# A change to a kernel

A Trainium2 kernel in raw Bass. Each change is traced through the code before it is run; then its result is given, and at the end why.

## The inputs

From the reference program:

~~~python
kernel_name = 'mk_gnn_resnorm_d4_gnn_r16_5b4d64'
~~~

The reference program's inputs, by name, type and shape:

~~~text
x: float32 [3125, 256]
src: int32 [100000]
dst: int32 [100000]
edge_attr_4: float32 [100000, 4]
edge_attr_8: float32 [100000, 8]
edge_weight: float32 [100000]
node_vec: float32 [3125]
L0_gnn_Wq: float32 [256, 256]
L0_gnn_bq: float32 [256]
L0_gnn_Wk: float32 [256, 256]
L0_gnn_bk: float32 [256]
L0_gnn_Wv: float32 [256, 256]
L0_gnn_bv: float32 [256]
L0_gnn_Wt: float32 [2, 8]
L0_gnn_bt: float32 [8]
L0_gnn_Wo: float32 [256, 256]
L0_gnn_bo: float32 [256]
L1_gnn_w1_s: float32 [64, 64]
L1_gnn_w1_v: float32 [64, 64]
L1_gnn_wsc_s: float32 [64, 64]
L1_gnn_wsc_v: float32 [64, 64]
L1_gnn_w2_s: float32 [128, 64]
L1_gnn_w2_v: float32 [128, 64]
L1_gnn_fc_w1: float32 [8, 64]
L1_gnn_fc_w2: float32 [64, 64]
L1_gnn_fc_w3: float32 [64, 256]
L1_gnn_g_s: float32 [64]
L1_gnn_g_v: float32 [64]
L2_gnn_Wq: float32 [256, 256]
L2_gnn_bq: float32 [256]
L2_gnn_Wk: float32 [256, 256]
L2_gnn_bk: float32 [256]
L2_gnn_Wv: float32 [256, 256]
L2_gnn_bv: float32 [256]
L2_gnn_Wo: float32 [256, 256]
L2_gnn_bo: float32 [256]
L3_gnn_W1: float32 [256, 256]
L3_gnn_b1: float32 [256]
L3_gnn_W2: float32 [256, 256]
L3_gnn_b2: float32 [256]
~~~

## The kernel

This version passes the check below. Parts that the changes do not touch are left out, as marked.

~~~python
from contextlib import ExitStack
import numpy as np
import concourse.bass as bass
from concourse import mybir
F32 = mybir.dt.float32
I32 = mybir.dt.int32
BF16 = mybir.dt.bfloat16
ALU = mybir.AluOpType
ACT = mybir.ActivationFunctionType
AX = mybir.AxisListType
P = 128
N_NODES = 3125
N_EDGES = 100000
D = 256
# ... lines 15 to 18 left out
MUL = 64
# ... lines 20 to 23 left out
NB = NT + 1
# ... lines 25 to 31 left out
NMA = NM + 6
# ... lines 33 to 35 left out
class Macro:
    def __init__(self, i, off, before=0, per=U):
        self.i, self.off, self.before, self.per = i, off, before, per
        self.u, self.v = off % per, off % 2
    def done(self, lag=0):
        return self.i * self.per + (self.off + 1 + CREDIT - lag + self.before)
    def turns(self, n, lag=0):
        return self.i * n + ((self.off // self.per + 1 - lag) * n + self.before // self.per * n)
    def index(self):
        return self.i * self.per + self.off
class Chain:
    def __init__(self, engine, sem):
        self.e, self.sem, self.n, self.i, self.per, self.at = engine, sem, 0, 0, 0, 0
# ... lines 49 to 52 left out
    def wait(self, n=None):
        self.e.wait_ge(self.sem, self.i * self.per + (self.n if n is None else n))
    def enter(self, i, per):
        self.i, self.per, self.at = i, per, self.n
    def leave(self, times):
        assert self.n - self.at == self.per, (self.n - self.at, self.per)
# ... lines 59 to 64 left out
def gnn_kernel(nc, io, out):
    ctx = ExitStack()
    with ctx:
# ... lines 68 to 85 left out
        x_sb = sb("x_sb", [P, NB, D])
        qz = sb("qz", [P, NB, D])
# ... lines 88 to 96 left out
        big = sb("big", [P, 4 * Q * D])
        work = sb("work", [P, 2432])
        tri = work[:, 0:P]
        small = sb("small", [P, 640])
# ... lines 101 to 103 left out
        ps = ctx.enter_context(nc.psum_tensor("ps", [P, 8, 512], F32))
# ... lines 105 to 111 left out
        V = nc.vector
        A = nc.scalar
        G = nc.gpsimd
# ... lines 115 to 128 left out
        def scratch(cols, dt=F32, shape=None):
            at = FREE["at"]
            FREE["at"] += cols
            assert FREE["at"] <= NB * (AC + D), FREE["at"]
# ... lines 133 to 143 left out
        many = qz[:, :, :].rearrange("p a b -> p (a b)")
        in_bucket = [(many[:, b * HE:(b + 1) * HE] if b < 16 else big[:, (b - 16) * HE:(b - 15) * HE]).bitcast(BF16)
# ... lines 146 to 148 left out
        assert (NMA * ME // P) % FR == 0
# ... lines 150 to 157 left out
        tot = small[0:NB, 0:1]
        tot_i = small[0:NB, 1:2].bitcast(I32)
        mac = small[0:NB, 2:3]
        offs = small[0:NB, 3:4]
        inc = small[0:1, 32:32 + NB]
        weigh = small[0:96, 320:333].bitcast(BF16)
        strip = small[:, 336:362].bitcast(BF16)
        tri_in = small[0:NB, 64:64 + NB]
        ring = small[:, 256:256 + 2 * 8 * WD]
        pring = small[:, 304:320].bitcast(I32)
        RH = 8
        jcmp = oh[0:1, :, :, :].rearrange("p a b c -> p (a b c)")
        def consts_vector(e):
            c = vchain(e)
            c(V.memset(x_sb[:, NT - 1:NB, :], 0.0))
# ... lines 173 to 188 left out
        def consts_sync(e):
# ... lines 190 to 195 left out
            e.dma_start(x_sb[:, 0:NT - 1, :],
                        x_in[0:(NT - 1) * P, :].rearrange("(j p) d -> p j d", p=P)).then_inc(S("s_x"), 16)
            e.dma_start(x_sb[0:LAST, NT - 1, :], x_in[(NT - 1) * P:N_NODES, :]).then_inc(S("s_x"), 16)
# ... lines 199 to 203 left out
        def consts_gpsimd(e):
            G.iota(iota[:, :], [[1, P]], base=0, channel_multiplier=0,
                   allow_small_or_imprecise_dtypes=True).then_inc(S("s_iota"), 1)
            G.iota(iota26[:, :], [[1, NB]], base=0, channel_multiplier=0,
                   allow_small_or_imprecise_dtypes=True).then_inc(S("s_iota"), 1)
            G.iota(pcol[:, :], [[1, 1]], base=0, channel_multiplier=1,
                   allow_small_or_imprecise_dtypes=True).then_inc(S("s_iota"), 1)
            G.iota(jcmp[:, 0:NMA], [[1, NMA]], base=0, channel_multiplier=0,
                   allow_small_or_imprecise_dtypes=True).then_inc(S("s_iota"), 1)
            G.memset(room[:, 0:FR * (WD + WS)], 0.0).then_inc(S("s_fillv"), 1)
            e.wait_ge(S("s_fillv"), 1)
            for w, k in ((WD, "d"), (WS, "s")):
                G.memset(fills[k].rearrange("p (r w) -> p r w", w=w)[:, :, 1:2], -1.0).then_inc(S("s_fillv"), 1)
        phase(sync=consts_sync, vector=consts_vector, gpsimd=consts_gpsimd)
        def sort(k):
# ... lines 219 to 232 left out
            def place(e):
# ... lines 234 to 295 left out
                wide = oh_wide[:, 0:NMA * NB].rearrange("p (m b) -> p m b", b=NB)
                e.wait_ge(S("s_fill"), 16 * 2 * FILLS)
                c(V.tensor_tensor(wide, bcast(jcmp[:, 0:NMA], 2, [1, NMA, NB]),
                                  bcast(inc, 1, [1, NMA, NB]), ALU.is_ge))
                c.wait()
                c(V.tensor_reduce(jf, wide, AX.X, ALU.add))
# ... lines 302 to 323 left out
        def write_by_dst():
# ... lines 325 to 328 left out
            def fill_ring(e):
                e.wait_ge(S("s_pos_d"), 1)
                def turn(i, at_i):
                    for h in range(2):
                        if at_i is not None:
                            e.wait_ge(slot_of[h], at_i * (16 * RH) + 16 * RH)
                        at = i * (2 * RH) + h * RH
                        for w, col in parts:
# ... lines 337 to 339 left out
                            A.activation(o, col[:, bass.ds(at, RH)], ACT.Copy).then_inc(S("s_ring_d"), 1)
                        A.activation(pring[:, h * RH:(h + 1) * RH], pos_i[:, bass.ds(at, RH)], ACT.Copy)\
                            .then_inc(S("s_ring_d"), 1)
                turn(0, None)
                with e.Fori(0, EC // (2 * RH) - 1) as i:
                    turn(i + 1, i)
            def scatter(e):
                per = len(parts) + 1
                e.wait_ge(S("s_fill"), 16 * 2 * FILLS)
                with e.Fori(0, EC // (2 * RH)) as i:
# ... lines 350 to 360 left out
        def write_by_src():
# ... lines 362 to 365 left out
            assert per_round * (rounds_ + 1) == EC and min(size) > 0 and begin[U] == per_round
# ... lines 367 to 373 left out
            def attrs(e, at, g):
                e.dma_start(rr[:, of(g), :], io["edge_attrs"][:, bass.ds(at, size[g]), :]).then_inc(came[g], 16)
            def fill(e, at, g):
                for w in range(2):
                    A.activation(rr[:, of(g), w], by_src[:, w, bass.ds(at, size[g])], ACT.Copy)
                A.activation(pr[:, of(g)], by_src[:, 2, bass.ds(at, size[g])].bitcast(I32), ACT.Copy)\
# ... lines 380 to 415 left out
        def first_projection():
            s_w, s_go, s_qz = sem("p0_w"), sem("p0_go"), sem("p0_qz")
            s_turn, s_xt, s_mm, s_kv = sem("p0_turn"), sem("p0_xt"), sem("p0_mm"), sem("p0_kv")
            s_out = [sem(f"p0_out{u}") for u in range(2)]
            w = wts[:, :].rearrange("p (c n) -> p c n", c=2)
            xt = work[:, 1024:2048].rearrange("p (u c) -> p u c", u=2)
            kv = big[:, 0:1024].rearrange("p (u c) -> p u c", u=2)
            table = kv0.rearrange("(j p) c -> j p c", p=P)
            def sync(e):
                for n, x in enumerate("qkv"):
# ... lines 426 to 429 left out
                for j in range(NB):
                    e.wait_ge(s_kv, j + 1)
                    e.dma_start(table[j], kv[:, j % 2, :]).then_inc(s_out[j % 2], 16)
                for u in range(2):
                    e.wait_ge(s_out[u], 16 * (NB // 2))
            def tensor(e):
                e.wait_ge(s_go, 1)
                e.wait_ge(s_w, 16 * 6)
                def turn(j):
                    if j >= 2:
                        e.wait_ge(s_xt, j - 1)
                    for c in range(2):
                        last = T.transpose(ps[:, j % 2, c * P:(c + 1) * P], x_sb[:, j, c * P:(c + 1) * P], ident[:, :])
# ... lines 443 to 457 left out
            def vector(e):
# ... lines 459 to 468 left out
                for j in range(NB):
# ... lines 470 to 472 left out
                    if j >= 2:
                        e.wait_ge(s_out[j % 2], 16 * (j // 2))
                    V.tensor_tensor(qz[:, j, :], ps[:, 2 + 2 * (j % 2), 0:D], rows[:, 0:D], ALU.add).then_inc(s_qz, 1)
# ... lines 476 to 496 left out
        def prepare_first(e):
            c = vchain(e)
            tp = rows[:, 64:64 + 3 * NB // 2].bitcast(BF16).rearrange("p (j t) -> p j t", t=3)
            left = small[:, 0:NB]
# ... lines 501 to 524 left out
        stage = big[:, 0:1024].rearrange("p (u c) -> p u c", u=2)
        def stages(tag, *names, credit=CREDIT):
            made = {}
            for n in names:
                made[n] = sem(f"{tag}_{n}")
                credits.append((made[n], credit))
            return made
        def row_bcast(src):
            return src.partition_broadcast(P)
        tile_sems = stages("tile", "copy", "turn", "xt", "mm", "evac")
        s_w = sem("tile_w")
        s_out = [sem(f"tile_out{u}") for u in range(2)]
        credits += [(one, 1) for one in s_out]
        s_ready = sem("tile_ready")
        rounds = {"all": 0, "out": 0, "loads": 0}
        def project(tag, n_chunks, zin, loads, groups, evac, out_dma=None, prepare=None, prep_ws=None,
                    stage_in=None, finish=None):
            s, before = tile_sems, NB * rounds["all"]
            kept = NB * rounds["out"]
            rounds["all"] += 1
            rounds["out"] += out_dma is not None
            ready = rounds["all"]
            rounds["loads"] += 16 * len(loads)
            loaded = rounds["loads"]
            wide = n_chunks * P
            def load(e):
                for dst_ap, src_ap in loads:
                    e.dma_start(dst_ap, src_ap).then_inc(s_w, 16)
                if out_dma is not None:
                    with e.Fori(0, NB // 2) as i:
                        for u in range(2):
                            m = Macro(i, u, before, 2)
                            at = e.snap(m.index())
                            e.wait_ge(s["evac"], m.done())
                            out_dma(e, at, stage[:, u, :]).then_inc(s_out[u], 16)
                    for u in range(2):
                        e.wait_ge(s_out[u], 8 * (NB + kept) + 1)
            def copies(e):
                e.wait_ge(s_ready, ready)
                with e.Fori(0, NB // 2) as i:
                    for u in range(2):
                        m = Macro(i, u, before, 2)
                        e.wait_ge(s["turn"], m.done(2))
                        to = xs[:, u, 0:wide]
                        if stage_in:
                            last = stage_in(bass.ds(m.index(), 1), to)
                        else:
                            last = G.tensor_copy(to, zin[:, bass.ds(m.index(), 1), 0:wide])
# ... lines 573 to 579 left out
            def products(e, m):
                e.wait_ge(s["xt"], m.done())
                e.wait_ge(s["evac"], m.done(2))
                for b, c0, c1, terms in groups:
                    for n, (c, w) in enumerate(terms):
                        last = T.matmul(ps[:, 2 + 2 * m.u + b, c0:c1], xt[:, m.u, c * P:(c + 1) * P], w,
                                        start=(n == 0), stop=(n == len(terms) - 1))
                last.then_inc(s["mm"], 1)
            def tensor(e):
                e.wait_ge(s_w, loaded)
                e.wait_ge(s_ready, ready)
                turn(e, Macro(0, 0, before, 2))
                with e.Fori(0, NB // 2 - 1) as i:
                    for u in range(2):
                        turn(e, Macro(i, u + 1, before, 2))
                        products(e, Macro(i, u, before, 2))
                end = NB // 2 - 1
                turn(e, Macro(end, 1, before, 2))
                products(e, Macro(end, 0, before, 2))
                products(e, Macro(end, 1, before, 2))
            def scalar(e):
                with e.Fori(0, NB // 2) as i:
                    for u in range(2):
                        m = Macro(i, u, before, 2)
                        e.wait_ge(s["turn"], m.done())
                        e.wait_ge(s["mm"], m.done(2))
                        A.activation(xt[:, u, 0:wide], ps[:, u, 0:wide], ACT.Copy).then_inc(s["xt"], 1)
            def vector(e):
                c = vchain(e)
                if prepare:
                    prepare(e, c)
                e.wait_ge(s_w, loaded)
                if prep_ws:
                    prep_ws(e, c)
                c.wait()
                e.sem_inc(s_ready, 1)
                start = c.n
                with e.Fori(0, NB // 2) as i:
                    for u in range(2):
                        c.n = start + u * (finish[0] if finish else 0)
                        if finish:
                            c.enter(i, 2 * finish[0])
                        m = Macro(i, u, before, 2)
                        e.wait_ge(s["mm"], m.done())
                        if out_dma is not None:
# ... lines 625 to 631 stand in the diff
                if finish:
                    c.i, c.per, c.n = 0, 0, start + NB * finish[0]
            phase(sync=load, gpsimd=copies, tensor=tensor, scalar=scalar, vector=vector)
        def store_rows(table, width):
            def go(e, m, src):
                t = table.rearrange("(j p) c -> j p c", p=P)
                return e.dma_start(t[bass.ds(m, 1)].rearrange("a p c -> p (a c)"), src[:, 0:width])
            return go
        junk = acc_raw[:, :, 0:D]
        def rstd(e, c, s_act, n, stat, scale, tmp):
            c(V.tensor_scalar(tmp, stat, scale, LN_EPS, ALU.mult, ALU.add))
            c.wait()
            e.sem_inc(s_act[0], 1)
            e.wait_ge(s_act[1], n)
# ... lines 646 to 652 stand in the diff
            mv = big[:, 2304:2304 + 2 * NB].rearrange("p (j k) -> p j k", k=2)
            todo = list(roots) + [tmp]
            base = roots_done[0]
            roots_done[0] += len(todo)
            def vector(e):
                c = vchain(e)
                n = base
# ... lines 660 to 668 stand in the diff
                rstd(e, c, s_act, n + 1, mv[:, :, 1], 1.0, tmp)
                for j in range(NB):
                    c(V.tensor_scalar(x_sb[:, j, :], x_sb[:, j, :], mv[:, j, 0:1], mv[:, j, 1:2],
                                      ALU.subtract, ALU.mult))
                c.wait()
                if after:
                    after(e, c)
            def scalar(e):
                for n, t in enumerate(todo):
                    e.wait_ge(s_act[0], base + n + 1)
                    A.activation(t, t, ACT.Sqrt).then_inc(s_act[1], 1)
            return vector, scalar
        s_gather = [sem(f"gathered{u}") for u in range(2 * U)]
        rounds_gathered = [0] * (2 * U)
        def gathers(slots, macros):
            before = list(rounds_gathered)
            for m in range(macros):
                rounds_gathered[m % slots] += 16 * Q
            return before
        def all_landed(e, totals):
            for u, n in enumerate(totals):
                if n:
                    e.wait_ge(s_gather[u], n)
        def macro_loops(ahead, first, body, after=None, start=0, side=None):
            def go(e):
# ... lines 694 to 699 left out
                with e.Fori(0, NM // U) as i:
# ... lines 701 to 706 left out
                if after:
                    after(e)
            return go
        iota4 = bcast(iota[:, :], 1, [P, Q, P])
        def attention(L, k, table):
            timed = L == 0
            only = ("ln", "mt", "dg", "mb", "td", "tx", "warm") if timed else ("s3", "st", "sp", "me")
# ... lines 714 to 728 left out
            prod = big[:, 0:Q * D].rearrange("p (q c) -> p q c", q=Q)
            pvb = big[:, Q * D:Q * D + 2 * Q * AC].rearrange("p (u q c) -> p u q c", u=2, q=Q)
            col = lambda a, n: small[:, a:a + n]
# ... lines 732 to 736 left out
            mr = small[0:H, 200:201]
            warm = small[:, 280:281]
            dg = small[0:H, 208:216]
            r1 = col(224, 32)
            s3 = small[:, 288:336].bitcast(BF16)
            st3 = small[:, 336:400].bitcast(BF16)
            nh = [work[:, c:c + 256].bitcast(BF16) for c in (2048, 1024)]
            sel = small[:, 400:416].bitcast(BF16)
# ... lines 745 to 753 left out
            tps = small[:, 256:268].rearrange("p (q t) -> p q t", t=3)
# ... lines 755 to 757 left out
            def record(e, m):
                at = e.snap(m.index() * Q)
                e.wait_ge(s["mq"], m.done(U))
                A.activation(r_sb[:, m.u, :, 0:WD], all_d[:, bass.ds(at, Q), :], ACT.Copy)
                A.activation(r_sb[:, m.u, :, WD], all_d[:, bass.ds(at, Q), 1], ACT.Relu, scale=NEG)\
                    .then_inc(s["rec"], 1)
            def have_record(e, m):
                if timed:
                    e.wait_ge(s["rec"], m.done())
                else:
                    e.wait_ge(s_rec[m.u], m.turns(16))
            def sync_a(e, m):
                at = e.snap(m.index())
                e.wait_ge(s["prod"], m.done(U))
                e.dma_start(r_sb[:, m.u, :, :].rearrange("p q w -> p (q w)"),
                            r[bass.ds(at, 1)].rearrange("a p c -> p (a c)")).then_inc(s_rec[m.u], 16)
# ... lines 774 to 787 left out
            def pool(e):
# ... lines 789 to 792 left out
                else:
                    def turn(e, M):
                        pool_a(e, M(AHEAD))
                        e.wait_ge(s_gather[M(0).u], M(0).turns(64) + gathered[M(0).u])
                        weight_values(e, M(0), G)
# ... lines 798 to 804 left out
            def queries(e, m, some=range(Q), j=None):
                j = bucket(e, m) if j is None else j
# ... lines 807 to 809 left out
                for q in some:
                    to = psQ[m.v][:, q * D:(q + 1) * D]
                    if timed:
                        last = T.matmul(to, oht[:, m.v, q * P:(q + 1) * P], qz[:, bass.ds(j, 1), :],
# ... lines 814 to 816 left out
                    T.matmul(to, o, qp[:, bass.ds(j, 1), 0:D], start=True, stop=False)
                    T.matmul(to, o, qp[:, bass.ds(j, 1), D:2 * D], start=False, stop=False)
                    last = T.matmul(to, o, top(qz[:, bass.ds(j, 1), :]), start=False, stop=True)
                if some[-1] == Q - 1:
                    last.then_inc(s["qx"], 1)
            def node_times(e, m):
# ... lines 823 to 826 left out
                for q in range(Q):
                    last = T.matmul(times[:, q, :], top(oht[:, m.v, q * P:(q + 1) * P]), tp[:, bass.ds(j, 1), :],
                                    start=True, stop=True)
                last.then_inc(s["tx"], 1)
            def maxima(e, m, z=None, ahead=None):
# ... lines 832 to 838 left out
                else:
                    j = bucket(e, ahead)
                    e.wait_ge(s["s3"], m.done())
                    T.transpose(bank7[0:96, 192:256].bitcast(BF16), s3, identb).then_inc(s["st"], 1)
# ... lines 843 to 898 left out
            def evac(e, m):
                e.wait_ge(s["tr"], m.done())
                e.wait_ge(s["qx"] if timed else s["me"], m.done(2))
                if not timed:
                    A.activation(nh[m.v], turned, ACT.Identity, scale=-1.0, bias=1.0)
                A.activation(oht[:, m.v, :], turned, ACT.Copy).then_inc(s["oht"], 1)
            def log_times(e, m):
                e.wait_ge(s["td"], m.done())
                A.activation(ln, ab, ACT.Ln, scale=1.0 / 3600.0, bias=1.0).then_inc(s["ln"], 1)
# ... lines 908 to 910 left out
            def act(e, m):
                if not timed:
                    e.wait_ge(s["st"], m.done())
# ... lines 914 to 919 left out
            def scalar(e):
# ... lines 921 to 925 left out
                evac(e, Macro(0, 0))
                evac(e, Macro(0, 1))
                if timed:
                    log_times(e, Macro(0, 0))
                    preload(e, Macro(0, 0))
                    evac(e, Macro(0, 2))
# ... lines 932 to 934 left out
                else:
                    act(e, Macro(0, 0))
                    evac(e, Macro(0, 2))
                def turn(e, M):
                    if timed:
                        preload(e, M(1))
                        evac(e, M(3))
# ... lines 942 to 944 left out
                    else:
                        act(e, M(1))
                        evac(e, M(3))
# ... lines 948 to 955 left out
            def bucket(e, m):
                return e.value_load(jmap[k][0:1, bass.ds(m.index(), 1)], min_val=0, max_val=NB - 1)
# ... lines 958 to 980 left out
            def score_timed(c, e, a, z, nxt, b, y):
# ... lines 982 to 1014 left out
                mj = m_run[:, bass.ds(ja, 1), :]
# ... lines 1016 to 1025 left out
            def score_plain(c, e, a, _z, nxt, _b, y):
# ... lines 1027 to 1050 left out
                mj = m_run[:, bass.ds(ja, 1), :]
# ... lines 1052 to 1061 left out
            def multiply(e, m):
                e.wait_ge(s_gather[m.u], m.turns(64) + gathered[m.u])
# ... lines 1064 to 1071 left out
            def rescale(c, e, m, j):
                aj = acc[:, bass.ds(j, 1), :].rearrange("p a (h c) -> p (a h) c", c=HC)
# ... lines 1074 to 1076 left out
            def add_sums(c, e, m, j, k_fl):
                aj = acc[:, bass.ds(j, 1), :].rearrange("p a (h c) -> p (a h) c", c=HC)
# ... lines 1079 to 1081 left out
            def dve(e):
# ... lines 1083 to 1096 left out
                def turn(e, M):
# ... lines 1098 to 1100 left out
                    c.enter(z.i, U * per)
                    score(c, e, M(1 + START), z, M(AHEAD + START), M(2 + START), M(START - 1))
                    assert c.n - c.at == per, (L, c.n - c.at)
# ... lines 1104 to 1106 left out
        def attention_by_node(table):
            s = stages("a2", "far", "oh", "tr", "oht", "qx", "prod", "s3", "st", "sp", "mq", "me", "f", "ef", "p",
# ... lines 1109 to 1122 left out
            prod = big[:, 0:Q * D].rearrange("p (q c) -> p q c", q=Q)
            pvb = big[:, Q * D:Q * D + 2 * Q * AC].rearrange("p (u q c) -> p u q c", u=2, q=Q)
            away = big[:, 3136:3648].rearrange("p (q n) -> p q n", q=Q)
            col = lambda a, n: small[:, a:a + n]
# ... lines 1127 to 1142 left out
            def load_record(e, m):
                at = e.snap(m.index())
                e.wait_ge(s["prod"], m.done(U))
                e.dma_start(r_sb[:, m.u, :, :].rearrange("p q w -> p (q w)"),
                            r[bass.ds(at, 1)].rearrange("a p c -> p (a c)")).then_inc(s_rec[m.u], 16)
            sync = macro_loops(U, load_record, lambda e, M: load_record(e, M(U)), start=1)
            def gather(e, m):
                e.wait_ge(s_rec[m.u], m.turns(16))
# ... lines 1151 to 1157 left out
            def weight_values(e, m):
                e.wait_ge(s_gather[m.u], m.turns(64) + gathered[m.u])
# ... lines 1160 to 1162 left out
                G.tensor_tensor(pw[:, :, :, 0:DH], gv, pw[:, :, :, DH:HC].to_broadcast([P, Q, H, DH]),
# ... lines 1164 to 1167 left out
            def pool(e):
                G.memset(acc, 0.0).then_inc(S("zeroed"), 1)
                macro_loops(U, gather, pool_turn, start=1)(e)
                all_landed(e, every_gather)
            def bucket(e, m):
                return e.value_load(jmap["s"][0:1, bass.ds(m.index(), 1)], min_val=0, max_val=NB - 1)
# ... lines 1174 to 1180 left out
            def queries(e, m):
# ... lines 1182 to 1184 left out
                for q in range(Q):
                    o = top(oht[m.u][:, q * P:(q + 1) * P])
                    to = psQ[:, q * D:(q + 1) * D]
                    T.matmul(to, o, qp[:, bass.ds(j, 1), 0:D], start=True, stop=False)
                    T.matmul(to, o, qp[:, bass.ds(j, 1), D:2 * D], start=False, stop=False)
                    last = T.matmul(to, o, top(qz[:, bass.ds(j, 1), :]), start=False, stop=True)
                last.then_inc(s["qx"], 1)
            def turn_scores(e, m):
# ... lines 1193 to 1198 left out
                last.then_inc(s["st"], 1)
            def node_scores(e, m, pair):
# ... lines 1201 to 1203 left out
                to = psH[pair % 2]
                for n in range(2):
                    T.matmul(to[:, n, :], bigI, nh[m.u], start=True, stop=False)
                for n in range(2):
                    h = 2 * pair + n
                    last = T.matmul(to[:, n, :], sel[:, h:h + 1].to_broadcast([P, P]), st3[m.v],
# ... lines 1210 to 1251 left out
            def one_hots(e, m):
                e.wait_ge(s_rec[m.u], m.turns(16))
                for q in range(Q):
                    last = A.activation(away[:, q, :], iota[:, :], ACT.Abs, scale=-1.0, bias=r_sb[:, m.u, q, 1:2])
# ... lines 1256 to 1258 left out
                A.activation(oh[:, m.u, :, :], away, ACT.Relu, scale=-1.0, bias=1.0).then_inc(s["oh"], 1)
            def keep_one_hots(e, m):
                e.wait_ge(s["tr"], m.done())
                A.activation(nh[m.u], turned, ACT.Identity, scale=-1.0, bias=1.0)
                A.activation(oht[m.u], turned, ACT.Copy).then_inc(s["oht"], 1)
            def keep_scores(e, m):
                e.wait_ge(s["st"], m.done())
# ... lines 1266 to 1288 left out
            def multiply(e, m):
                e.wait_ge(s_gather[m.u], m.turns(64) + gathered[m.u])
# ... lines 1291 to 1303 left out
            def by_head(j):
                return acc[:, bass.ds(j, 1), :].rearrange("p a (h c) -> p (a h) c", c=HC)
# ... lines 1306 to 1315 left out
            def vector_turn(c, e, M, k_sc, start=False):
# ... lines 1317 to 1329 left out
                mj = m_run[:, bass.ds(ja, 1), :]
# ... lines 1331 to 1343 left out
            def vector(e):
# ... lines 1345 to 1362 left out
                def turn(e, M):
                    c = Chain(e, cB)
                    c.n = first + M(0).off * per
                    c.enter(M(0).i, U * per)
                    vector_turn(c, e, lambda lag: M(1 + lag), c.n)
                    assert c.n - c.at == per
                macro_loops(0, None, turn)(e)
            phase(sync=sync, gpsimd=pool, scalar=scalar, tensor=tensor, vector=vector)
        wk = wts[:, :].rearrange("p (c n) -> p c n", c=2)
        def halves(w):
            return w.rearrange("(c p) n -> p c n", p=P)
        def qkv(tag, L, table):
            loads = []
            for n, x in enumerate("qkv"):
                loads.append((wk[:, :, n * D:(n + 1) * D], halves(io[f"L{L}_gnn_W{x}"])))
                loads.append((rows[:, n * D:(n + 1) * D], row_bcast(io[f"L{L}_gnn_b{x}"])))
            groups = [(0, 0, D, [(c, wk[:, c, 0:D]) for c in range(2)]),
                      (1, 0, 2 * D, [(c, wk[:, c, D:3 * D]) for c in range(2)])]
            def scaled(e, c):
                c(V.tensor_scalar(wk[:, :, 0:D], wk[:, :, 0:D], DH ** -0.5, None, ALU.mult))
                c(V.tensor_scalar(rows[:, 0:D], rows[:, 0:D], DH ** -0.5, None, ALU.mult))
# ... lines 1384 to 1390 stand in the diff
                    c(V.tensor_copy(qp[:, at, part * D:(part + 1) * D], qz[:, at, :]))
# ... lines 1392 to 1398 stand in the diff
            def prep(e, c):
                if prepare:
                    prepare(e, c)
            def bias(e, c):
# ... lines 1403 to 1409 stand in the diff
            return G.tensor_tensor(to.rearrange("p (a h c) -> p a h c", a=1, c=DH), acc4[:, at, :, 0:DH],
                                   bcast(factors[:, at, :], 3, [P, 1, H, DH]), ALU.mult)
        def softmax_over_edges():
            gmax = small[:, 0:H]
            F = big[:, 1024:1024 + NT * H]
            Fv = F.rearrange("p (j h) -> p j h", h=H)
            den = big[:, 1280:1280 + NT * H].rearrange("p (j h) -> p j h", h=H)
            part = small[:, 8:16]
            rz = small[:, 16:24]
            def vector(e):
                c = vchain(e)
                c(V.tensor_reduce(gmax, m_run[:, 0:NT, :].rearrange("p j h -> p h j"), AX.X, ALU.max))
                c.wait()
# ... lines 1423 to 1428 left out
                c(V.reciprocal(rz, ps[:, 7, 0:H]))
                c.wait()
                c(V.tensor_tensor(Fv, Fv, bcast(rz, 1, [P, NT, H]), ALU.mult))
                c.wait()
                c(V.memset(factors[:, NT, :], 0.0))
                c.wait()
            def scalar(e):
                e.wait_ge(S("n0_f"), 1)
                A.activation(F, F, ACT.Exp).then_inc(S("n0_e"), 1)
            def tensor(e):
                e.wait_ge(S("n0_f"), 2)
                T.matmul(ps[:, 7, 0:H], ones[:, :], part, start=True, stop=True).then_inc(S("n0_z"), 1)
            phase(vector=vector, scalar=scalar, tensor=tensor)
# ... lines 1442 to 1448 stand in the diff
        def layer1():
            wy = wts[:, 0:2 * 2 * P].rearrange("p (c n) -> p c n", c=2)
            def w_blocks(c, sel_):
                return wy[:, c, sel_ * P:(sel_ + 1) * P]
            w_zero = sem("p1_zero")
            loads = []
            for c in range(2):
                for which, (ws, wv) in enumerate((("L1_gnn_w1_s", "L1_gnn_w1_v"), ("L1_gnn_wsc_s", "L1_gnn_wsc_v"))):
                    for half in range(2):
                        w = ws if c == 0 and half == 0 else wv
                        loads.append((w_blocks(c, which)[half * MUL:(half + 1) * MUL, half * MUL:(half + 1) * MUL],
                                      io[w]))
            groups = [(c, 0, 2 * P, [(c, wy[:, c, :])]) for c in range(2)]
            def split(e, c):
                c(V.tensor_copy(qz[:, :, 0:MUL], x_sb[:, :, 0:MUL]))
                for d in range(3):
                    c(V.tensor_copy(qz[:, :, (d + 1) * MUL:(d + 2) * MUL], x_sb[:, :, MUL + d::3]))
                c.wait()
            def evac(e, m, pp, st):
                V.tensor_scalar(qz[:, bass.ds(m.index(), 1), :].rearrange("p a (c n) -> p (a c) n", c=2),
                                pp[:, :, P:2 * P], y_scale, None, ALU.mult)
                return V.tensor_scalar(st[:, 0:D].rearrange("p (c n) -> p c n", c=2), pp[:, :, 0:P],
                                       y_scale, None, ALU.mult)
# ... lines 1472 to 1475 left out
            project("p1", 2, qz, loads, groups, evac, store_rows(y1, D), prepare=split)
# ... lines 1477 to 1494 left out
            msg = [big[:, u * 2048:(u + 1) * 2048].rearrange("p (q c h n) -> p q c h n", q=Q, c=4, h=2)
# ... lines 1496 to 1499 left out
            def sync_a(e, m):
                i = e.snap(m.index())
                e.wait_ge(s["msg"], m.done(U))
                r = recs["s"].rearrange("(p m q) w -> m p (q w)", p=P, q=Q)
                e.dma_start(r_sb[:, m.u, :, :].rearrange("p q w -> p (q w)"),
                            r[bass.ds(i, 1)].rearrange("a p c -> p (a c)")).then_inc(s_rec[m.u], 16)
            def sync(e):
                e.wait_ge(S("e1_go"), 1)
                for q in range(Q):
                    half, t = q // 2 * MUL, q % 2
                    e.dma_start(fc1[t][WS * q + 6:WS * q + 14, half:half + MUL], io["L1_gnn_fc_w1"]).then_inc(S("e1_fc"), 16)
                for half in (0, MUL):
                    e.dma_start(fc2[half:half + MUL, half:half + MUL], io["L1_gnn_fc_w2"]).then_inc(S("e1_fc"), 16)
                    e.dma_start(fc3[half:half + MUL, :], io["L1_gnn_fc_w3"]).then_inc(S("e1_fc"), 16)
                macro_loops(3, sync_a, lambda e, M: sync_a(e, M(3)))(e)
            def pool_a(e, m):
                e.wait_ge(s_rec[m.u], m.turns(16))
# ... lines 1517 to 1523 left out
            def transposes(e, m):
                e.wait_ge(s_rec[m.u], m.turns(16))
# ... lines 1526 to 1539 left out
            def layer_3(e, m):
                e.wait_ge(s["g2"], m.done())
                e.wait_ge(s["wr"], m.done(1))
                for t in range(2):
                    for half in (0, MUL):
                        q = half // MUL * 2 + t
                        last = T.matmul(psW[:, q].rearrange("p k n -> p (k n)"),
                                        h2[half:half + MUL, t * P:(t + 1) * P], fc3[half:half + MUL, :],
# ... lines 1548 to 1576 left out
            def act(e, m):
# ... lines 1578 to 1585 left out
                A.activation(h2, ps[:, 0, 0:2 * P], ACT.Silu, scale=MUL ** -0.5).then_inc(s["g2"], 1)
# ... lines 1587 to 1591 left out
            def one_hot(e, m, q):
                if q == 0:
                    e.wait_ge(s_rec[m.u], m.turns(16))
# ... lines 1595 to 1598 left out
            def messages(c, e, m, nxt):
                y = rows_y[m.u]
                yv = y[:, :, MUL:4 * MUL].rearrange("p q (d n) -> p q d n", d=3)
                shd = r_sb[:, m.u, :, 3:6]
                shb = bcast(shd, 3, [P, Q, 3, MUL])
                o = msg[m.v]
                e.wait_ge(s_gather[m.u], m.turns(64) + gathered[m.u])
# ... lines 1606 to 1616 left out
                k_wb = c(V.tensor_tensor(wb, psW[:, :, 1, :], y[:, :, 0:MUL], ALU.mult))
                c.wait(k_dot)
                V.tensor_tensor(o[:, :, 0, 1, :], psW[:, :, 3, :], dot, ALU.mult)
                V.tensor_tensor(o[:, :, 0, 0, :], wac[:, :, 0, :], y[:, :, 0:MUL], ALU.mult)
                V.tensor_tensor(o[:, :, 1:4, 1, :], bcast(wac[:, :, 1, :], 2, [P, Q, 3, MUL]), yv, ALU.mult)\
                    .then_inc(s["wr"], 1)
                c.wait(k_wb)
                V.tensor_tensor(o[:, :, 1:4, 0, :], bcast(wb, 2, [P, Q, 3, MUL]), shb, ALU.mult)\
                    .then_inc(s["msg"], 1)
            def add_sums(c, e, m):
                j = e.value_load(jmap["s"][0:1, bass.ds(m.index(), 1)], min_val=0, max_val=NB - 1)
                e.wait_ge(s["flush"], m.done(1))
                e.wait_ge(s["sum"], m.done())
                dj, aj = deg[:, bass.ds(j, 1)], acc[:, bass.ds(j, 1), :]
                V.tensor_tensor(dj, dj, psDeg[m.v], ALU.add)
                V.tensor_tensor(aj, aj, ps[:, 5 + m.v, :], ALU.add).then_inc(s["flush"], 1)
            def dve(e):
# ... lines 1634 to 1645 left out
                def turn(e, M):
                    c = Chain(e, cB)
                    c.n = per * M(1).off
                    c.enter(M(1).i, U * per)
                    messages(c, e, M(1), M(3))
                    assert c.n - c.at == per
                    add_sums(c, e, M(0))
                macro_loops(0, None, turn)(e)
            def pool(e):
                G.memset(acc, 0.0).then_inc(S("zeroed"), 1)
# ... lines 1656 to 1661 left out
            dn = small[:, 0:NB]
            def by_degree(at, to):
                return G.tensor_tensor(to.rearrange("p (a n) -> p a n", a=1), acc[:, at, :],
                                       bcast(dn[:, at], 2, [P, 1, 2 * D]), ALU.mult)
            def scale(e):
                c = vchain(e)
                c(V.tensor_scalar(deg[:, :], deg[:, :], 1.0, None, ALU.max))
                c.wait()
                e.sem_inc(s_act[0], 1)
                e.wait_ge(s_act[1], 1)
                c(V.reciprocal(dn, deg[:, :]))
                c.wait()
            def root(e):
                e.wait_ge(s_act[0], 1)
                A.activation(deg[:, :], deg[:, :], ACT.Sqrt).then_inc(s_act[1], 1)
            phase(vector=scale, scalar=root)
# ... lines 1678 to 1699 stand in the diff
                for j in range(NB):
                    zs, zv = qz[:, j, 0:MUL], qz[:, j, MUL:D].rearrange("p (d n) -> p d n", d=3)
                    c(V.scalar_tensor_tensor(zs, zs, st_[:, j:j + 1], rows[:, 0:MUL], ALU.mult, ALU.mult))
                    c(V.scalar_tensor_tensor(zv, zv, st_[:, NB + j:NB + j + 1],
                                             bcast(rows[:, MUL:2 * MUL], 1, [P, 3, MUL]), ALU.mult, ALU.mult))
                c.wait()
                zs = qz[:, :, 0:MUL]
                xs_ = x_sb[:, :, 0:MUL]
                c(V.tensor_tensor(xs_, xs_, zs, ALU.add))
                for d in range(3):
                    xd = x_sb[:, :, MUL + d::3]
                    c(V.tensor_tensor(xd, xd, qz[:, :, (d + 1) * MUL:(d + 2) * MUL], ALU.add))
                c.wait()
            v1_, a1_ = layernorm("l1", before=rms, roots=[small[:, 192:192 + 2 * NB]])
            phase(vector=v1_, scalar=a1_)
        layer1()
        def softmax_by_node(e, c):
            den = acc4[:, :, :, DH]
            c(V.tensor_scalar(den, den, 1e-30, None, ALU.max))
            c.wait()
            c(V.reciprocal(factors, den))
            c.wait()
        def layer2():
# ... lines 1723 to 1729 stand in the diff
            gathered = gathers(U, NM + 3)
            every_gather = list(rounds_gathered)
            r_sb = rec["d"]
            acc = acc_raw[:, :, 0:D]
            def record(e, m):
                at = e.snap(m.index() * Q)
                e.wait_ge(s["sum"], m.done(U))
                A.activation(r_sb[:, m.u, :, 0:WD], all_d[:, bass.ds(at, Q), :], ACT.Copy).then_inc(s["rec"], 1)
            def sync(e):
                e.dma_start(x3.rearrange("(j p) c -> p j c", p=P), x_sb[:, :, :]).then_inc(S("e3_x"), 16)
                e.wait_ge(S("e3_x"), 16)
            def pool_a(e, m):
                e.wait_ge(s["rec"], m.done())
# ... lines 1743 to 1753 left out
            def pe(e, m):
                e.wait_ge(s["oh"], m.done())
                e.wait_ge(s_gather[m.u], m.turns(64) + gathered[m.u])
# ... lines 1757 to 1768 left out
                                           r_sb[:, m.u, q, 2:3], ALU.is_equal, ALU.mult)
                last.then_inc(s["oh"], 1)
            def dve_b(e, m):
                j = e.value_load(jmap["d"][0:1, bass.ds(m.index(), 1)], min_val=0, max_val=NB - 1)
                e.wait_ge(s["flush"], m.done(1))
                e.wait_ge(s["sum"], m.done())
                aj = acc[:, bass.ds(j, 1), :]
                V.tensor_tensor(aj, aj, ps[:, 5 + m.v, 0:D], ALU.add).then_inc(s["flush"], 1)
            def dve(e):
                V.memset(acc, 0.0).then_inc(S("e3_z"), 1)
                e.wait_ge(S("e3_z"), 1)
                macro_loops(3, dve_a, lambda e, M: (dve_a(e, M(3)), dve_b(e, M(0))))(e)
            phase(sync=sync, gpsimd=pool, scalar=macro_loops(U, record, lambda e, M: record(e, M(U))),
# ... lines 1782 to 1811 stand in the diff
                c.wait()
                c(V.reciprocal(n2, n2))
                c.wait()
                for j in range(NB):
                    c(V.scalar_tensor_tensor(x_sb[:, j, :], z[:, j, :], n2[:, j:j + 1], x_sb[:, j, :],
                                             ALU.mult, ALU.add))
                c.wait()
            v, a = layernorm("l3", before=normalize, roots=[small[:, 128:128 + NB]])
            phase(vector=v, scalar=a)
            def store(e):
                e.dma_start(out[0:(NT - 1) * P, :].rearrange("(j p) d -> p j d", p=P), x_sb[:, 0:NT - 1, :])\
                    .then_inc(S("s_out"), 16)
                e.dma_start(out[(NT - 1) * P:N_NODES, :], x_sb[0:LAST, NT - 1, :]).then_inc(S("s_out"), 16)
                e.wait_ge(S("s_out"), 32)
# ... lines 1826 to 1890 left out
~~~

## The check

Each version is built for the chip and then run in the instruction-level simulator with its race detector on. The run must end, and the outputs must be finite and agree with the reference within bounds. A version can fail by a data race, a semaphore race, a deadlock, NaN or inf, wrong values, a read of memory that it has not written, or a refusal by the build. The simulator fills memory that was never written with NaN and refuses most reads of bytes that still belong to an earlier tile.

## Change 1, to the kernel above

~~~diff
--- before.py
+++ after.py
@@ -625,7 +625,7 @@
                             e.wait_ge(s_out[u], Macro(i, u, kept, 2).turns(16, 1) + 1)
                         if finish:
                             evac(e, m, ps[:, 2 + 2 * u:4 + 2 * u, :], stage[:, u, :], c).then_inc(s["evac"], 1)
-                            finish[1](e, m, c)
+                            finish[1](e, m, c, s["evac"])
                             assert c.n == start + (u + 1) * finish[0]
                         else:
                             evac(e, m, ps[:, 2 + 2 * u:4 + 2 * u, :], stage[:, u, :]).then_inc(s["evac"], 1)
@@ -646,7 +646,7 @@
             c(V.reciprocal(stat, tmp))
             c.wait()
         roots_done = [0]
-        def layernorm(tag, before=None, after=None, roots=()):
+        def layernorm(tag, before=None, after=None, roots=(), have_stats=False):
             s_act = (S("ln_go"), S("ln_root"))
             tmp = small[:, 64:64 + NB]
             stats = big[:, 2048:2048 + 6 * NB].rearrange("p (j k) -> p j k", k=6)
@@ -660,9 +660,10 @@
                 if before:
                     before(e, c, s_act, base + 1)
                     n += 1
-                for j in range(NB):
-                    c(V.bn_stats(stats[:, j, :], x_sb[:, j, :]))
-                c.wait()
+                if not have_stats:
+                    for j in range(NB):
+                        c(V.bn_stats(stats[:, j, :], x_sb[:, j, :]))
+                    c.wait()
                 for j in range(NB):
                     c(V.bn_aggr(mv[:, j, :], stats[:, j, :]))
                 c.wait()
@@ -1384,7 +1385,7 @@
             def evac(e, m, pp, st, c):
                 c(V.tensor_tensor(qz[:, bass.ds(m.index(), 1), :], pp[:, 0, 0:D], rows[:, 0:D], ALU.add))
                 return V.tensor_tensor(st, pp[:, 1, :], rows[:, D:3 * D], ALU.add)
-            def split(e, m, c):
+            def split(e, m, c, _evac):
                 at = bass.ds(m.index(), 1)
                 for part in range(2):
                     c.wait()
@@ -1392,7 +1393,13 @@
                     c.wait()
                     c(V.tensor_tensor(qz[:, at, :], qz[:, at, :], qp[:, at, part * D:(part + 1) * D], ALU.subtract))
             project(tag, 2, x_sb, loads, groups, evac, store_rows(table, 2 * D), prep_ws=scaled, finish=(5, split))
-        def add_to_x(e, m, pp, st):
+        bn = big[:, 2048:2048 + 6 * NB].rearrange("p (j k) -> p j k", k=6)
+        def of_block(t, m):
+            return t[:, bass.ds(m.index(), 1), :].rearrange("p a n -> p (a n)")
+        def block_stats(e, m, c, evac):
+            e.wait_ge(evac, m.done())
+            V.bn_stats(of_block(bn, m), of_block(x_sb, m))
+        def add_to_x(e, m, pp, st, c):
             xj = x_sb[:, bass.ds(m.index(), 1), :]
             return V.tensor_tensor(xj, xj, pp[:, 0, 0:D], ALU.add)
         def out_proj(tag, L, prepare=None):
@@ -1403,7 +1410,7 @@
                 c(V.tensor_tensor(x_sb[:, :, :], x_sb[:, :, :], bcast(rows[:, 0:D], 1, [P, NB, D]), ALU.add))
             loads = [(wk[:, :, 0:D], halves(io[f"L{L}_gnn_Wo"])), (rows[:, 0:D], row_bcast(io[f"L{L}_gnn_bo"]))]
             project(tag, 2, qz, loads, [(0, 0, D, [(c, wk[:, c, 0:D]) for c in range(2)])], add_to_x,
-                    prepare=prep, prep_ws=bias, stage_in=weighted)
+                    prepare=prep, prep_ws=bias, stage_in=weighted, finish=(0, block_stats))
         acc4 = acc_raw[:, :, 0:AC].rearrange("p j (h c) -> p j h c", c=HC)
         factors = big[:, 1024:1024 + NB * H].rearrange("p (j h) -> p j h", h=H)
         def weighted(at, to):
@@ -1442,7 +1449,7 @@
         attention(0, "d", kv0)
         softmax_over_edges()
         out_proj("o0", 0)
-        v_ln, a_ln = layernorm("l0")
+        v_ln, a_ln = layernorm("l0", have_stats=True)
         phase(vector=v_ln, scalar=a_ln)
         INV_SQRT3 = 3.0 ** -0.5
         y_scale = MUL ** -0.5
@@ -1678,22 +1685,23 @@
             out_scale = (2 * MUL) ** -0.5 * MUL ** -0.5
             def w_adjust(e, c):
                 c(V.tensor_scalar(w2[MUL:P, 0, :], w2[MUL:P, 0, :], INV_SQRT3, None, ALU.mult))
-            def evac2(e, m, pp, st):
+            squares = small[:, 128:128 + 2 * NB]
+            def sum_squares(e, m, c, evac):
+                e.wait_ge(evac, m.done())
+                for n, (a, b) in enumerate(((0, MUL), (MUL, D))):
+                    z = of_block(qz, m)[:, a:b]
+                    c(V.tensor_tensor_reduce(of_block(junk, m)[:, a:b], z, z, 1.0, 0.0, ALU.mult, ALU.add,
+                                             squares[:, bass.ds(m.index() + n * NB, 1)]))
+            def evac2(e, m, pp, st, c):
                 t = qz[:, bass.ds(m.index(), 1), :]
                 return V.scalar_tensor_tensor(t, pp[:, 0, 0:D], out_scale, t, ALU.mult, ALU.add)
             project("o1", 4, acc, [(w2[:, 0, :], io["L1_gnn_w2_s"]), (w2[:, 1, :], io["L1_gnn_w2_v"]),
                                    (rows[:, 0:MUL], row_bcast(io["L1_gnn_g_s"])),
                                    (rows[:, MUL:2 * MUL], row_bcast(io["L1_gnn_g_v"]))],
                     [(0, c * MUL, (c + 1) * MUL, [(c, w2[:, min(c, 1), :])]) for c in range(4)], evac2,
-                    prep_ws=w_adjust, stage_in=by_degree)
+                    prep_ws=w_adjust, stage_in=by_degree, finish=(2, sum_squares))
             def rms(e, c, s_act, n_root):
-                st_, tmp_ = small[:, 128:128 + 2 * NB], small[:, 192:192 + 2 * NB]
-                for j in range(NB):
-                    for n, (a, b) in enumerate(((0, MUL), (MUL, D))):
-                        z = qz[:, j, a:b]
-                        c(V.tensor_tensor_reduce(junk[:, j, a:b], z, z, 1.0, 0.0, ALU.mult, ALU.add,
-                                                 st_[:, n * NB + j:n * NB + j + 1]))
-                c.wait()
+                st_, tmp_ = squares, small[:, 192:192 + 2 * NB]
                 c(V.tensor_scalar(st_[:, NB:2 * NB], st_[:, NB:2 * NB], 1.0 / 3.0, None, ALU.mult))
                 c.wait()
                 rstd(e, c, s_act, n_root, st_, 1.0 / MUL, tmp_)
@@ -1723,7 +1731,7 @@
             qkv("p2", 2, kv2)
             attention_by_node(kv2)
             out_proj("o2", 2, prepare=softmax_by_node)
-            v, a = layernorm("l2")
+            v, a = layernorm("l2", have_stats=True)
             phase(vector=v, scalar=a)
         def layer3():
             s = stages("e3", "rec", "oh", "sum", "flush")
@@ -1782,30 +1790,29 @@
                   tensor=tensor, vector=dve)
             wide = acc_raw[:, :, 0:2 * D]
             w4 = wts[:, 0:4 * D].rearrange("p (c n) -> p c n", c=4)
-            def inputs_(e, c):
-                nb = wide[:, :, 0:D]
-                c(V.scalar_tensor_tensor(nb, x_sb[:, :, :], 1.0, nb, ALU.add, ALU.mult))
-                c.wait()
+            n2 = small[:, 128:128 + NB]
+            def leaky_squares(e, m, c, evac):
+                z = of_block(qz, m)
+                e.wait_ge(evac, m.done())
+                c(V.scalar_tensor_tensor(z, z, 0.2, z, ALU.mult, ALU.max))
+                c.wait()
+                c(V.tensor_tensor_reduce(of_block(junk, m), z, z, 1.0, 0.0, ALU.mult, ALU.add,
+                                         n2[:, bass.ds(m.index(), 1)]))
             def both_inputs(at, to):
-                G.tensor_copy(to[:, 0:D], wide[:, at, 0:D])
+                G.scalar_tensor_tensor(to[:, 0:D], x_sb[:, at, :].rearrange("p a n -> p (a n)"), 1.0,
+                                       wide[:, at, 0:D].rearrange("p a n -> p (a n)"), ALU.add, ALU.mult)
                 return G.tensor_copy(to[:, D:2 * D], x_sb[:, at, :])
             def bias(e, c):
                 c(V.tensor_tensor(rows[:, 0:D], rows[:, 0:D], rows[:, D:2 * D], ALU.add))
-            def evac(e, m, pp, st):
+            def evac(e, m, pp, st, c):
                 return V.tensor_tensor(qz[:, bass.ds(m.index(), 1), :], pp[:, 0, 0:D], rows[:, 0:D], ALU.add)
             project("o3", 4, wide, [(w4[:, 0:2, :], halves(io["L3_gnn_W2"])), (w4[:, 2:4, :], halves(io["L3_gnn_W1"])),
                                     (rows[:, 0:D], row_bcast(io["L3_gnn_b1"])),
                                     (rows[:, D:2 * D], row_bcast(io["L3_gnn_b2"]))],
-                    [(0, 0, D, [(c, w4[:, c, :]) for c in range(4)])], evac, prepare=inputs_, prep_ws=bias, stage_in=both_inputs)
+                    [(0, 0, D, [(c, w4[:, c, :]) for c in range(4)])], evac, prep_ws=bias, stage_in=both_inputs,
+                    finish=(2, leaky_squares))
             def normalize(e, c, s_act, n):
                 z = qz[:, :, :]
-                n2 = small[:, 128:128 + NB]
-                c(V.scalar_tensor_tensor(z, z, 0.2, z, ALU.mult, ALU.max))
-                c.wait()
-                for j in range(NB):
-                    c(V.tensor_tensor_reduce(junk[:, j, :], z[:, j, :], z[:, j, :], 1.0, 0.0, ALU.mult, ALU.add,
-                                             n2[:, j:j + 1]))
-                c.wait()
                 e.sem_inc(s_act[0], 1)
                 e.wait_ge(s_act[1], n)
                 c(V.tensor_scalar(n2, n2, 1e-12, None, ALU.max))
~~~

### Trace

1. Hunks, in order.
- `project`: `finish[1]` now also receives `s["evac"]`.
- `layernorm`: new `have_stats` skips the `bn_stats` loop and its `c.wait()`.
- `qkv.split`: takes an unused fourth argument.
- New `bn` (`big` columns 2048..2203), `of_block`, `block_stats`. `add_to_x` gains `c`, and `out_proj` passes `finish=(0, block_stats)`.
- `l0` and `l2` use `have_stats=True`.
- `o1`: `squares` (`small` 128..179) and `sum_squares` with `finish=(2, ...)`. `evac2` gains `c`, and `rms` loses its reduction.
- `o3`: `inputs_` is gone and its arithmetic moves to `G.scalar_tensor_tensor`. `leaky_squares` has `finish=(2, ...)`, and `normalize` loses its first two operations and their waits.

2. Signatures. With `finish` the call is `evac(e, m, ..., stage[:, u, :], c)`. Its users are `qkv` (already five arguments), `add_to_x`, `evac2` and the `o3` `evac`, all now five. `p1` has no `finish`, and its `evac` keeps four. The callbacks `split`, `block_stats`, `sum_squares` and `leaky_squares` each take four. This closes.

3. Does each new wait name the right count? `m.done()` is `i*2 + u + 1 + CREDIT + before`. For i=0, u=0 it is before+CREDIT+1, reached by block 0's evacuation. For i=6, u=1 it is before+CREDIT+14, by block 13's. For i=12, u=1 it is before+CREDIT+26, by the last of NB=26. The increment is attached to the evacuation issued just before the wait, so there is no cycle. Only Vector's evacuations increment it inside the loop, and the formula equals the one in `load`.

4. Chain counts. With 0 per block, `c.n = start + u*0`, `enter(i, 0)`, and the assert sees `start`. No `c.wait()` runs in `block_stats`. With 2 per block, u=0 begins at start, u=1 at start+2, per=4. In `leaky_squares` at i=0, u=0 the wait is start+1; at i=6, u=1 it is 24+start+3 = start+27, after 26 earlier increments plus the leaky one. At i=12, u=1 it is 48+start+3 = start+51, and the total ends at start+52, matching `start + NB * finish[0]`. The increments come from one strict-FIFO engine. This closes.

5. Is `bn_stats` reading stale x? The Trainium skill's VectorE page says the DRAIN does not make a same-engine read-after-write safe. Here `e.wait_ge(evac, m.done())` stands between the add into `x_sb[:, m]` and the read. The bias was added before the loop and waited on by the `c.wait()` ahead of `s_ready`. Block m+1's add touches other bytes. Width 256 into six columns is the same operand shape as before.

6. `bn_stats` carries no increment. Can `bn_aggr` of the next phase read it early? For the last block's `bn_stats` the only order is the boundary of `phase`, whose body is left out. The printed code already leans on it. In the old version the last `add_to_x` is not waited on by Vector, yet the next phase's `bn_stats` reads `x_sb`. `split`'s final subtract writes `qz` without a following wait in its phase, and attention's TensorE reads `qz` in another phase. So a passing version needs the boundary to order completed Vector work. The new `bn_aggr` read rests on the same boundary.

7. The same question for `rms` and `normalize`. `rms` reads `squares` on Vector at its start. `normalize` does `e.sem_inc(s_act[0], 1)` at once, and ScalarE takes Sqrt of `n2`. The reductions belong to the earlier phase, however, so the boundary stands between them and these reads. The s_act counts are unchanged: one root plus `tmp`, with the same `sem_inc`.

8. Is `bn` overwritten during `out_proj`? `stage` is `big` 0..1023 and `factors` is 1024..1231 with H=8. `bn` is 2048..2203 and `mv` starts at 2304. The definition of `xs` is left out, so its place cannot be checked here. Nothing printed in that phase touches 2048..2203. `layernorm` names the same columns `stats`, so the name change is harmless.

9. `junk` is `acc_raw[:, :, 0:D]`, and Pool reads that memory in the same phases. Does Vector overwrite a block not yet read? For `o1`, Pool reads block m in `by_degree`. The transpose, `xt`, the matmuls with `s["mm"]`, Vector's evacuation and the wait on `evac` then follow. The `junk` write for m comes after all of these. While Vector writes block 0, Pool may read block 2 or later, which are different rows. Block 25 is read and then written once. For `o3` the Pool read of `wide[:, at, 0:D]` precedes through the same chain. The signalling lines inside `copies` and `turn` are left out but unchanged. No block is read again later: layer 1's accumulator is finished with, and `o3` is its last use.

10. `small` overlaps: `dn` is 0..25, read by Pool during `o1`. `squares` is 128..179, rms's `tmp_` is 192..243 and layernorm's `tmp` is 64..89. All are disjoint. Indices `m.index() + n*26` run 0..25 and 26..51, the layout that `st_[:, NB:2*NB]` expects. Every column is written before `rms` reads it.

11. Merging `a n` when a has size 1 and the row is wider than D: is it accepted by the builder? The unchanged `t[bass.ds(m, 1)].rearrange("a p c -> p (a c)")` in `store_rows` merges a size-one dimension whose stride is not the inner extent. The new form is of that kind.

12. Pool's new instruction reads `x_sb` and `wide`, both SBUF, and writes `xs`, SBUF, so the PSUM ban is not met. It computes (x+1)*nb, as `inputs_` did. Its output and the following copy use disjoint halves of `to`. Each core finishes its own share of the first before the second, and the second carries the completion, as with the two copies before. Nothing alters `x_sb` during `o3`. Whether the build takes `scalar_tensor_tensor` on this engine the Trainium skill does not say, and the shape is an ordinary two-input elementwise one. The accumulator's producer is the previous phase, ordered as in step 6.

13. Arithmetic: `leaky_squares` applies max(0.2z, z) in place once per block, waits, then reduces, so the sums are those of the old code. `l1` and `l3` keep their own `bn_stats` because x changes in `before`. `l0` and `l2` have no `before`, so the stored statistics describe the final x. `qz` is not an input of `o0`, `o1` or `o3`, since each uses `stage_in`. PSUM is handed back at evacuation, and no callback reads it.

14. Weighing: no certain fault appears. The riskiest new access is the `junk` write over the accumulator that Pool is streaming, closed by `e.wait_ge(s["mm"], m.done())` before each evacuation and `e.wait_ge(evac, m.done())` after it. The remaining doubts are Pool's acceptance of the fused operation and the unseen place of `xs`. The forecast is that the version passes.

Verdict before the run: it passes the check (chance of passing: 84 in 100).

### Result

The version was refused by the build.

~~~text
ValueError: I-1539: Engine Pool is invalid for TensorScalarPtr instruction. Must be DVE. A scalar_tensor_tensor runs only on the Vector engine (DVE), and the compiler refuses the program. Use nc.vector.scalar_tensor_tensor
  line 1856, in _: run_awaited(e, programs["gpsimd"])
  line 1846, in run_awaited: fn(e)
  line 570, in copies: last = stage_in(bass.ds(m.index(), 1), to)
  line 1802, in both_inputs: G.scalar_tensor_tensor(to[:, 0:D], x_sb[:, at, :].rearrange("p a n -> p (a n)"), 1.0,
~~~

## Trying a fix

Message I-1539 says that a `scalar_tensor_tensor` is a TensorScalarPtr instruction, which only the Vector engine takes. Its line 1802 is `G.scalar_tensor_tensor(...)` in `both_inputs`, reached through `stage_in` at line 570 of `copies`, a Pool program. The change set this off by moving `inputs_` from `V` to `G`; step 12 left the engine's acceptance open. No other `G.` call printed has that form. A repair that keeps this work on Pool has to form (x+1)*nb per block with operations that Pool takes. Since (x+1)*nb = x*nb + nb, two `G.tensor_tensor` calls do it, the form `by_degree` already uses. The second reads what the first writes, so it needs a completion wait, counted by block. Restoring the whole-tensor Vector pass would undo this part.

~~~diff
--- before.py
+++ after.py
@@ -568,5 +568,5 @@
                         to = xs[:, u, 0:wide]
                         if stage_in:
-                            last = stage_in(bass.ds(m.index(), 1), to)
+                            last = stage_in(bass.ds(m.index(), 1), to, e, m)
                         else:
                             last = G.tensor_copy(to, zin[:, bass.ds(m.index(), 1), 0:wide])
@@ -1414,5 +1414,5 @@
         acc4 = acc_raw[:, :, 0:AC].rearrange("p j (h c) -> p j h c", c=HC)
         factors = big[:, 1024:1024 + NB * H].rearrange("p (j h) -> p j h", h=H)
-        def weighted(at, to):
+        def weighted(at, to, _e, _m):
             return G.tensor_tensor(to.rearrange("p (a h c) -> p a h c", a=1, c=DH), acc4[:, at, :, 0:DH],
                                    bcast(factors[:, at, :], 3, [P, 1, H, DH]), ALU.mult)
@@ -1668,5 +1668,5 @@
             s_act = (sem("o1_go"), sem("o1_root"))
             dn = small[:, 0:NB]
-            def by_degree(at, to):
+            def by_degree(at, to, _e, _m):
                 return G.tensor_tensor(to.rearrange("p (a n) -> p a n", a=1), acc[:, at, :],
                                        bcast(dn[:, at], 2, [P, 1, 2 * D]), ALU.mult)
@@ -1799,7 +1799,11 @@
                 c(V.tensor_tensor_reduce(of_block(junk, m), z, z, 1.0, 0.0, ALU.mult, ALU.add,
                                          n2[:, bass.ds(m.index(), 1)]))
-            def both_inputs(at, to):
-                G.scalar_tensor_tensor(to[:, 0:D], x_sb[:, at, :].rearrange("p a n -> p (a n)"), 1.0,
-                                       wide[:, at, 0:D].rearrange("p a n -> p (a n)"), ALU.add, ALU.mult)
+            s_prod = sem("o3_prod")
+            def both_inputs(at, to, e, m):
+                nb = wide[:, at, 0:D].rearrange("p a n -> p (a n)")
+                G.tensor_tensor(to[:, 0:D], x_sb[:, at, :].rearrange("p a n -> p (a n)"), nb, ALU.mult)\
+                    .then_inc(s_prod, 1)
+                e.wait_ge(s_prod, m.index() + 1)
+                G.tensor_tensor(to[:, 0:D], to[:, 0:D], nb, ALU.add)
                 return G.tensor_copy(to[:, D:2 * D], x_sb[:, at, :])
             def bias(e, c):
~~~

Pool now issues only `tensor_tensor` and `tensor_copy`. The wait value `m.index() + 1` runs from 1 to 26, one increment per block, and each later increment follows the earlier wait on Pool. The final copy still carries completion, as before. The new risks are one more semaphore and rounding that differs slightly. The refusal may also have hidden faults in the Vector callbacks, which perhaps were not built yet; that is the larger doubt. Chance of passing: 80 in 100.

The patched version passed the check.

The pass confirms that the two `G.tensor_tensor` calls cure the refusal and keep the per-block work on Pool; the patched version was not run on a chip. The wait on `s_prod` was not tested alone, so the run does not show whether the second call needs it. "Pool now issues only" those two operations holds inside `both_inputs`: `consts_gpsimd` also issues `iota` and `memset`. That the final copy "still carries completion" was a guess at left-out lines of `copies`.

## Why change 1 failed

The builder's engine rule decides, as its message gives it: the fused operation is taken on the Vector engine alone. The refusal comes while the program is built, and by that engine rule no semaphore, address or ordering enters into it. Before the change, `inputs_` issued the operation on `V` through `prepare`, and Pool only copied the finished product and `x_sb`.

On a chip. The build refuses this version, so no program exists and nothing reaches a chip.

The trace in hindsight. Step 12 went wrong. It looked at the right instruction and then let "the shape is an ordinary two-input elementwise one" stand for acceptance. Shape does not settle which engine takes an instruction. Each printed `scalar_tensor_tensor` of the passing kernel, in `rms`, `evac2`, `inputs_` and `normalize`, is issued on `V`, while the printed Pool operations are `tensor_copy`, `tensor_tensor`, `iota` and `memset`. That pattern hints at the limit without proving it. Step 14 named this doubt but ranked the `junk` write above it as the riskiest access.

Step 7 rested on a phase boundary whose body is left out. The patched version keeps `leaky_squares` and the immediate `e.sem_inc(s_act[0], 1)` in `normalize`, so its pass agrees with step 7. It also keeps the `junk` writes over the accumulator, and the check reported no race there, as step 9 argued.

Step 4's counts stand: start+27 for the wait at i=6, u=1, and start+52 in all. Step 8's ranges also recount correctly: `bn` ends at 2203 and `mv` starts at 2304. Step 13's "`qz` is not an input" of `o1` holds only for what Pool stages: `evac2` reads `qz` on Vector as its addend, before `sum_squares` reads the block, so its conclusion is not touched.

To carry over. When a change moves a fused operation such as `scalar_tensor_tensor` from the Vector engine to Pool, check first that the instruction is allowed on Pool at all, before its operands, ordering or arithmetic. An engine that takes `tensor_tensor` need not take the fused form.
